# A change to a kernel

A Trainium2 kernel in raw Bass. Each change is traced through the code before it is run; then its result is given, and at the end why.

## The kernel

This version passes the check below. Parts that the changes do not touch are left out, as marked.

~~~python
from contextlib import ExitStack
import numpy as np
import concourse.bass as bass
from concourse import mybir
F32 = mybir.dt.float32
ALU = mybir.AluOpType
ACT = mybir.ActivationFunctionType
AX = mybir.AxisListType.X
P = 128
TC = 512
NJ = TC // P
LN_EPS = 1e-5
RMS_EPS = float(np.finfo(np.float32).eps)
A_FLOOR = 1e-4
# ... lines 15 to 23 left out
class Queue:
    def __init__(self):
        self.items, self.seen = [], {}
    def put(self, make, after=(), done=None, n=1):
        waits = []
        for t in after:
            if t is None:
                continue
            sem, value = t
            if self.seen.get(sem.name, 0) < value:
                self.seen[sem.name] = value
                waits.append(t)
        self.items.append((waits, make, done.sem if done else None, n))
        return done.up(n) if done else None
# ... lines 38 to 44 left out
def block_kernel(nc, x, w_in, w_x, w_dt, b_dt, a_log, bc_bias, bc_norm, freqs, d_skip, w_out,
                 ln1_g, ln1_b, w1, b1, ln2_g, ln2_b, w2, b2, ident_in, tri_in, out, rows_dram):
    T, DM = x.shape
    KD = DM // P
    E = w_out.shape[1] * P
    KE = E // P
    NS = a_log.shape[2]
    NF = NS // 2
    HID = w1.shape[2]
    KH = HID // P
    NCH = T // TC
    PER_BATCH = NCH // 2
    HALF = TC // 2
    NROW = 2 * NS + 2
# ... lines 59 to 65 stand in the diff
    PI = 3.1415925
    with ExitStack() as ctx:
        total = [0]
        def sb(name, shape, dt=F32):
            total[0] += int(np.prod(shape[1:])) * 4
            return ctx.enter_context(nc.sbuf_tensor(name, shape, dt))
        def psum(name):
            return ctx.enter_context(nc.psum_tensor(name, [P, 512], F32))
        def count(name):
            return Count(ctx.enter_context(nc.semaphore(name)))
        ident = sb("ident", [P, P])
        tri = sb("tri", [P, P])
        ones = sb("ones", [P, P])
        w_in_sb = sb("w_in_sb", [P, KD, 2 * E])
        w_x_sb = sb("w_x_sb", [P, KE, 2 * NS + 2])
        w_out_sb = sb("w_out_sb", [P, KE, DM])
        w1_sb = sb("w1_sb", [P, KD, HID])
        w2_sb = sb("w2_sb", [P, KH, DM + 1])
        w_dt_sb = sb("w_dt_sb", [P, KE])
        b_dt_sb = sb("b_dt_sb", [P, KE])
        d_sb = sb("d_sb", [P, KE])
        a_sb = sb("a_sb", [P, KE, NS])
# ... lines 88 to 90 left out
        ln1_g_sb = sb("ln1_g_sb", [P, KD])
        ln1_b_sb = sb("ln1_b_sb", [P, KD])
        b1_sb = sb("b1_sb", [P, KH])
        ln2_g_sb = sb("ln2_g_sb", [P, KH])
        ln2_b_sb = sb("ln2_b_sb", [P, KH])
        sum_w2 = sb("sum_w2", [P, DM])
        bias_w2 = sb("bias_w2", [P, DM])
# ... lines 98 to 100 left out
        tern = sb("tern", [P, 4])
        stage = sb("stage", [P, NJ, DM])
# ... lines 103 to 109 left out
        wide = sb("wide", [P, KE * TC])
        dt = sb("dt", [P, DT_SLOTS, TC])
        ssm = sb("ssm", [P, NJ, 2 * NS + 2])
        mdt = sb("mdt", [P, NJ])
        before = sb("before", [P, 2, NJ + 1])
# ... lines 115 to 118 left out
        bc = sb("bc", [P, NJ, NS, 2])
        bc_sq = sb("bc_sq", [P, NJ, NS, 2])
        ms = sb("ms", [P, NJ, 2])
        rms = sb("rms", [P, NJ, 2])
        rope_a = sb("rope_a", [P, NJ, NF, 2])
        rope_b = sb("rope_b", [P, NJ, NF, 2])
        lam_e = sb("lam_e", [P, NJ])
        lam_bc = sb("lam_bc", [P, TC])
# ... lines 127 to 138 stand in the diff
        yg = sb("yg", [P, KE, TC])
        x2 = sb("x2", [P, NJ, DM])
        h_t = sb("h_t", [P, KD, TC])
        sq = sb("sq", [P, 2, HALF])
        stats2 = sb("stats2", [P, NJ, 6])
        mv2 = sb("mv2", [P, NJ, 2])
        rstd2 = sb("rstd2", [P, NJ])
        newton2 = sb("newton2", [P, 2 * NJ])
# ... lines 147 to 158 stand in the diff
                 "c_ffn c_res c_store c_stat2 c_rstd2_a c_rstd2 c_blast c_bstate c_lamld c_setup").split()
        k = {name: count(name) for name in names}
        c_piece = [count(f"c_piece{n}") for n in range(NS)]
        pe, act, dve, pool, sp = (Queue() for _ in range(5))
        free_banks = [(i, None) for i in range(4)]
        def take():
            assert free_banks, "no bank is free here"
            return free_banks.pop(0)
# ... lines 167 to 184 stand in the diff
        dve.put(lambda e: e.memset(rows_tm[:, :, :], 0.0), done=k["c_setup"])
        consts_set = dve.put(lambda e: e.memset(inv_e[:, :], 1.0 / E), done=k["c_setup"])
        act.put(lambda e: e.preload_act_table_set(SCAN_TABLE))
        a_exp = act.put(lambda e: e.activation(a_sb[:, :, :], a_sb[:, :, :], ACT.Exp), (loaded,), k["c_actprep"])
        a_ready = dve.put(lambda e: e.tensor_scalar(a_sb[:, :, :], a_sb[:, :, :], -1.0, -A_FLOOR, ALU.mult, ALU.min),
                          (a_exp, loaded), k["c_wprep"])
        f0 = act.put(lambda e: e.activation(ang[:, 0, :], freq_sb[:, :], ACT.Abs), (), k["c_actprep"])
        f1 = act.put(lambda e: e.activation(ang[:, 1, :], ang[:, 0, :], ACT.Exp, scale=-1.0), (f0,), k["c_actprep"])
        f2 = act.put(lambda e: e.activation(ang[:, 2, :], ang[:, 1, :], ACT.Ln, bias=1.0), (f1,), k["c_actprep"])
# ... lines 194 to 241 stand in the diff
        def rsqrt(var, y, tmp, eps, scale, after, c_a, c_d):
            t1, t2 = tmp
            yield 1
            a = act.put(lambda e: e.activation(t1, var, ACT.Ln, bias=eps[:, :], scale=scale), after, c_a)
            a = act.put(lambda e: e.activation(y, t1, ACT.Exp, scale=-0.5), (a,), c_a)
            eps_v = LN_EPS if eps is ln_eps else RMS_EPS
            yield 1
            dve.put(lambda e: e.tensor_tensor(t1, y, y, ALU.mult), (a,), c_d)
            d = dve.put(lambda e: e.tensor_scalar(t2, var, scale, eps_v, ALU.mult, ALU.add), (a,), c_d)
            d = dve.put(lambda e: e.tensor_tensor(t1, t1, t2, ALU.mult), (d,), c_d)
# ... lines 252 to 257 stand in the diff
            for j in range(NJ):
                t = dve.put(lambda e, j=j: e.bn_stats(stats[:, j, :], stage[:, j, :]), (S[c]["x"],), k["c_stat"])
# ... lines 260 to 266 stand in the diff
                            (r,), k["c_norm"])
            S[c]["xn"] = t
        def transpose_x(c):
            S[c]["xt"] = []
            for i in range(KD):
                b, fr = take()
                for j in range(NJ):
                    t = pe.put(lambda e, i=i, j=j, b=b: e.transpose(psum_f[b][:, j * P:(j + 1) * P],
                                                                   stage[:, j, i * P:(i + 1) * P], ident[:, :]),
                               (S[c]["xn"], fr, loaded), k["c_xt"])
                S[c]["xt"].append((b, t))
# ... lines 278 to 284 left out
        def project_x(c):
            S[c]["proj"] = []
            for m in range(KE):
                b, fr = take()
# ... lines 289 to 295 left out
            for m, (b, t) in enumerate(S[c]["proj"]):
                xs, free = free_slots.pop(0)
# ... lines 298 to 303 left out
        def project_z(c):
            S[c]["zproj"] = []
            for j in range(NJ):
                b, fr = take()
# ... lines 308 to 322 left out
        def project_dt(c):
            b, fr = take()
# ... lines 325 to 330 left out
            yield 1
            b, fr = take()
            for j in range(NJ):
                for m in range(KE):
                    t = pe.put(lambda e, j=j, m=m, b=b: e.matmul(
                        psum_f[b][:, j * NROW:(j + 1) * NROW], slots[:, S[c]["xs", m], j * P:(j + 1) * P], w_x_sb[:, m, :],
                        start=m == 0, stop=m == KE - 1), (fr,), k["c_ssm"])
            S[c]["ssm_pe"] = t
            S[c]["ssm"] = (b, t)
        def slot(c, m):
            return (KE * c + m) % DT_SLOTS
        def softplus_dt(c):
# ... lines 343 to 365 stand in the diff
            for j in range(NJ):
                for m in range(KE):
                    t = pe.put(lambda e, j=j, m=m: e.matmul(psum_f[b][:, at + j:at + j + 1],
                                                            dt[:, slot(c, m), j * P:(j + 1) * P], inv_e[:, :],
                                                            start=m == 0, stop=m == KE - 1),
                               (S[c]["dt"], fr), k["c_mdt"])
            R["mdt_pe"] = t
            S[c]["mdt"] = t
        def sums_dt(c):
# ... lines 375 to 390 left out
        def bc_norms(c):
# ... lines 392 to 396 left out
            bias = bc_bias_sb[:, :, :].rearrange("p n a -> p (n a)").unsqueeze(1).broadcast_to([P, NJ, 2 * NS])
# ... lines 398 to 412 left out
        def angles(c):
# ... lines 414 to 416 left out
            fr = freq_sb[:, :].unsqueeze(1).broadcast_to([P, NJ, NF])
# ... lines 418 to 438 left out
        def sines(c):
# ... lines 440 to 442 left out
        def rope(c):
# ... lines 444 to 466 left out
            d = dve.put(lambda e: e.tensor_reduce(newton[:, 0:NJ], bc_sq[:, :, :, 0], AX, ALU.add), (d,), cd)
            d = dve.put(lambda e: e.tensor_scalar(rows_tm[:, :, NCB], newton[:, 0:NJ], -1.0, None, ALU.mult), (d,),
                        cd)
            d = dve.put(lambda e: e.tensor_scalar(lam_e[:, :], lam_e[:, :], 1.0, None, ALU.add), (S[c]["lam_a"],), cd)
# ... lines 471 to 473 left out
            R["rope"] = R["lam_free"] = S[c]["rope"] = d
        def transpose_rows(c):
            b, fr = take()
            for j in range(NJ):
                t = pe.put(lambda e, j=j, b=b: e.transpose(psum_f[b][:, j * P:(j + 1) * P], rows_tm[:, j, :],
                                                          ident[:, :]), (S[c]["rope"], fr), k["c_rowt"])
            R["gt"] = t
            yield 1
            t = act.put(lambda e: e.copy(rows_sb[0:NROW, :], psum_f[b][0:NROW, :]), (t, R.get("row_st"), R.get(("sq", 1))),
                        k["c_row_ev"])
            give(b, t)
            R["row_st"] = S[c]["row_st"] = sp.put(lambda e: e.dma_start(rows_dram[c], rows_sb[0:NROW, :]), (t,),
                                                 k["c_row_st"], 16)
        def load_lam(c):
            for dst, row in ((lam_bc, LAM), (ncb_bc, NCB)):
                t = sp.put(lambda e, dst=dst, row=row: e.dma_start(dst[:, :], rows_dram[c][row, :].partition_broadcast(P)),
                           (S[c]["row_st"], R.get("wq")), k["c_lamld"], 16)
            S[c]["lam"] = t
        def load_pieces(c):
            for i in range(NS // 2):
# ... lines 494 to 500 stand in the diff
                (S[c]["row_st"], R.get(("u", n // 2)), R.get(("p", n // 2)), R.get("b_last")), c_piece[n], 16)
        def make_wq(c, m):
            cd = k["c_wq"]
            d_ = dt[:, slot(c, m), :]
            xs = S[c]["xs", m]
            (ws, w_free), (qs, q_free) = free_slots.pop(0), free_slots.pop(0)
# ... lines 507 to 579 stand in the diff
            nxt = after_pair(c, m, i, U_AHEAD)
# ... lines 581 to 594 stand in the diff
                                                       ident[:, :], start=j == 0, stop=False, is_transpose=True,
                                                       skip_group_check=True),
                               (S[c][f"q{m}"], R.get("gate")), k["c_y"])
                free_slots.append((S[c]["qs", m], (t,)))
# ... lines 599 to 608 stand in the diff
            R["b_last"] = dve.put(lambda e: e.tensor_copy(b_last[:, :], bcb[:, :, 0, TC - 1]), after, k["c_blast"])
        def gate(c, m):
            R["gate"] = S[c][f"gate{m}"] = dve.put(
                lambda e: e.tensor_tensor(gated[:, :, :], psum_y[:, :].rearrange("p (j e) -> p j e", j=NJ),
                                          zs[:, :, m * P:(m + 1) * P], ALU.mult),
                (S[c][f"y{m}"], S[c]["zs"], R.get("gt")), k["c_gate"])
        def transpose_gated(c, m):
            b, fr = take()
            for j in range(NJ):
                t = pe.put(lambda e, j=j, b=b: e.transpose(psum_f[b][:, j * P:(j + 1) * P], gated[:, j, :],
                                                          ident[:, :]), (S[c][f"gate{m}"], fr), k["c_gt"])
# ... lines 620 to 622 left out
            give(b, t)
            S[c]["yg"] = t
        def load_residual(c):
            S[c]["res"] = sp.put(lambda e: e.dma_start(x2[:, :, :], x[c * TC:(c + 1) * TC, :].rearrange(
                "(j p) d -> p j d", p=P)), (R.get("x2_free"),), k["c_xres"], 16)
        def project_out(c):
            S[c]["outp"] = []
            for h in range(NJ // 2):
                b, fr = take()
                for j2 in range(2):
                    j = 2 * h + j2
# ... lines 634 to 640 stand in the diff
        def minus_mean_rstd(after):
            d = dve.put(lambda e: e.tensor_tensor(nmr[:, :], mv2[:, :, 0], rstd2[:, :], ALU.mult), after,
                        k["c_rstd2"])
            return dve.put(lambda e: e.tensor_scalar(nmr[:, :], nmr[:, :], -1.0, None, ALU.mult), (d,), k["c_rstd2"])
        def attn_norm(c):
            for j in range(NJ):
                b, t = S[c]["outp"][j // 2]
                d = dve.put(lambda e, j=j, b=b: e.bn_stats(stats2[:, j, :],
                                                          psum_f[b][:, (j % 2) * DM:(j % 2 + 1) * DM]), (t,),
# ... lines 650 to 686 left out
        def transpose_h(c):
            S[c]["ht"] = []
            for i in range(KD):
                b, fr = take()
# ... lines 691 to 697 left out
            for i, (b, t) in enumerate(S[c]["ht"]):
                t = act.put(lambda e, i=i, b=b: e.activation(h_t[:, i, :], psum_f[b][:, :], ACT.Identity,
                                                             scale=ln1_g_sb[:, i:i + 1], bias=ln1_b_sb[:, i:i + 1]),
                            (t, R.get("f1")), k["c_ht_ev"])
                give(b, t)
            S[c]["h_t"] = t
        def ffn_up(c, half):
            for m in range(0, KH, 2):
                b, fr = take()
                for m2 in range(2):
                    for i in range(KD):
# ... lines 709 to 721 stand in the diff
                a2 = act.put(lambda e, part=part: e.activation(hid[:, 4 * part:4 * part + 4, :],
                                                               hid[:, 4 * part:4 * part + 4, :], ACT.Gelu), (a,),
                             k["c_gelu"])
            act.put(lambda e: e.preload_act_table_set(SCAN_TABLE))
            S[c][f"gelu{half}"] = a2
        def ffn_down(c, half):
            banks = [take() for _ in range(2)]
            def square(m):
                return act.put(lambda e, m=m: e.activation(sq[:, m % 2, :], hid[:, m, :], ACT.Square),
                               (S[c][f"gelu{half}"], R.get(("sq", m % 2)), R.get("row_st")), k["c_sq"])
            nxt = square(0)
            yield 1
            for m in range(KH):
                ts, nxt = nxt, square(m + 1) if m + 1 < KH else None
                for j in range(2):
                    b, fr = banks[j]
                    pe.put(lambda e, m=m, j=j, b=b: e.matmul(
                        psum_f[b][:, 0:DM + 1], hid[:, m, j * P:(j + 1) * P], w2_sb[:, m, :], start=m == 0,
                        stop=m == KH - 1, skip_group_check=True), (S[c][f"gelu{half}"], fr), k["c_f2"])
                    t = pe.put(lambda e, m=m, j=j, b=b: e.matmul(
                        psum_f[b][:, DM + 1:DM + 2], sq[:, m % 2, j * P:(j + 1) * P], w2_sb[:, m, DM:DM + 1],
                        start=False, stop=m == KH - 1, skip_group_check=True), (ts,), k["c_f2"])
                R[("sq", m % 2)] = t
                yield 1
            R["hid_free"] = t
            cd = k["c_ffn"]
            sl = slice(2 * half, 2 * half + 2)
            for j in range(2):
                b = banks[j][0]
                d = dve.put(lambda e, j=j, b=b: e.tensor_copy(mv2[:, 2 * half + j, :], psum_f[b][:, DM:DM + 2]),
                            (t,), cd)
            d = dve.put(lambda e: e.tensor_tensor(nmr[:, sl], mv2[:, sl, 0], mv2[:, sl, 0], ALU.mult), (d,), cd)
            d = dve.put(lambda e: e.tensor_tensor(mv2[:, sl, 1], mv2[:, sl, 1], nmr[:, sl], ALU.subtract), (d,), cd)
            d = dve.put(lambda e: e.tensor_scalar(mv2[:, sl, 1], mv2[:, sl, 1], 0.0, None, ALU.max), (d,), cd)
            d2 = dve.put(lambda e: e.tensor_scalar(nmr[:, sl], mv2[:, sl, 0], -1.0, None, ALU.mult), (d,), cd)
            r = yield from rsqrt(mv2[:, sl, 1], rstd2[:, sl], (newton2[:, 0:2], newton2[:, NJ:NJ + 2]), ln_eps,
                                 1.0, (d2,), k["c_rstd2_a"], k["c_rstd2"])
            for j in range(2):
                b, jj = banks[j][0], 2 * half + j
                d = dve.put(lambda e, b=b, jj=jj: e.scalar_tensor_tensor(
                    out=stage[:, jj, :], in0=sum_w2[:, :], scalar=nmr[:, jj:jj + 1], in1=psum_f[b][:, 0:DM],
                    op0=ALU.mult, op1=ALU.add), (r, S[c]["stage_read"]), cd)
                give(b, d)
                d = dve.put(lambda e, jj=jj: e.scalar_tensor_tensor(
                    out=stage[:, jj, :], in0=stage[:, jj, :], scalar=rstd2[:, jj:jj + 1], in1=bias_w2[:, :],
                    op0=ALU.mult, op1=ALU.add), (d,), cd)
            S[c]["o"] = d
        def last_norm(c):
# ... lines 770 to 776 left out
            for j in range(NJ):
                d = dve.put(lambda e, j=j: e.scalar_tensor_tensor(
                    out=x2[:, j, :], in0=stage[:, j, :], scalar=rstd2[:, j:j + 1], in1=x2[:, j, :], op0=ALU.mult,
                    op1=ALU.add), (r,), k["c_res"])
            R["stage_free"] = [d]
            for j in range(NJ):
                d = dve.put(lambda e, j=j: e.tensor_scalar(x2[:, j, :], x2[:, j, :], nmr[:, j:j + 1], None, ALU.add),
                            (d,), k["c_res"])
            R["x2_free"] = sp.put(lambda e: e.dma_start(out[c * TC:(c + 1) * TC, :].rearrange(
# ... lines 786 to 803 stand in the diff
            now = c * KE * NS + at
            for pos, stage_of, which in SIDE:
                if pos == at and 0 <= c + which < NCH:
                    steps = stage_of(c + which)
                    if steps is not None:
                        going.append([now, steps])
# ... lines 810 to 812 left out
                        g_[0] = now + next(g_[1])
                    except StopIteration:
                        going.remove(g_)
# ... lines 816 to 829 stand in the diff
                side(c, at)
                side(c, at + 1)
                if late_pair:
                    add_up(*late_pair)
                late_pair = (c, m, i) if c < NCH else None
        sp.put(lambda e: None, (R["x2_free"],))
        with nc.Block() as block:
            @block.sync
            def _(e):
                sp.run(e)
            @block.tensor
# ... lines 841 to 851 left out
def kernel(**inputs):
# ... lines 853 to 856 left out
    B, L, DM = x.shape
    E, NS = a["attn_A_log"].shape
    HID = a["ffn_w1"].shape[0]
# ... lines 860 to 866 left out
        "w_in": tiles(a["attn_W_in"].T),
        "w_x": tiles(a["attn_W_x"].T[:, order]),
        "w_dt": columns(a["attn_W_dt"][:, 0]),
        "b_dt": columns(a["attn_b_dt"]),
        "a_log": tiles(a["attn_A_log"]),
# ... lines 872 to 875 left out
        "w_out": tiles(a["attn_W_out"].T),
        "ln1_g": columns(a["ffn_ln1_g"]),
        "ln1_b": columns(a["ffn_ln1_b"]),
        "w1": tiles(a["ffn_w1"].T),
# ... lines 880 to 882 left out
        "w2": tiles(a["ffn_w2"].T),
# ... lines 884 to 896 left out
~~~

## The check

Each version is built for the chip and then run in the instruction-level simulator with its race detector on. The run must end, and the outputs must be finite and agree with the reference within bounds. A version can fail by a data race, a semaphore race, a deadlock, NaN or inf, wrong values, a read of memory that it has not written, or a refusal by the build. The simulator fills memory that was never written with NaN and refuses most reads of bytes that still belong to an earlier tile. The race detector takes semaphore waits and drains, with what follows from them, as order. Queue order serves between TensorE's matmuls and transposes, except in the row-tile case below; on another engine it does not order a compute instruction's write after an earlier compute instruction's read, whatever the distance. It also counts as data races, when nothing orders them, two engines on one PSUM bank and 32-partition quadrant, reads included; two matmuls from different row tiles of one tiling mode into one bank and quadrant; and two Pool instructions in which different Q7 cores both read or both write the same 16 partitions, the cores being counted from each operand's start partition. A wait on an engine's compute instruction covers its earlier compute instructions. Most reads of SBUF or PSUM bytes last written under another tensor's name are refused, padding included.

## Change 1, to the kernel above

~~~diff
--- before.py
+++ after.py
@@ -59,7 +59,9 @@
     LAM, NCB = 2 * NS, 2 * NS + 1
     DT_SLOTS = KE + 2
     N_SLOTS = 9
-    G_PAIRS, U_PAIRS = 3, 2
+    RING = 6
+    U_AHEAD = 2
+    DA_BANKS = 3
     C1 = 6.28125
     C2 = float(np.float32(int((2 * np.pi - C1) * 2 ** 20)) / 2 ** 20)
     C3 = float(2 * np.pi - C1 - C2)
@@ -127,12 +129,10 @@
         ncb_bc = sb("ncb_bc", [P, TC])
         bcb = sb("bcb", [P, NS, 2, TC])
         b_last = sb("b_last", [P, NS])
-        lead = sb("lead", [P, TC])
         r_dt = sb("r_dt", [P, TC])
         late = sb("late", [P, 1])
         slots = sb("slots", [P, N_SLOTS, TC])
-        u = sb("u", [P, U_PAIRS, 2, TC])
-        g = sb("g", [P, G_PAIRS, 2, TC])
+        ring = sb("ring", [P, RING, 2, TC])
         state = sb("state", [P, KE, NS])
         gated = sb("gated", [P, NJ, P])
         rows_tm = gated
@@ -147,12 +147,10 @@
         nmr = sb("nmr", [P, NJ])
         rows_sb = sq[:, :, :].rearrange("p a t -> p (a t)")
         hid = wide[:, :].rearrange("p (m t) -> p m t", m=KH)
-        soft = wide[:, :].rearrange("p (m t) -> p m t", m=KE)
-        psum_da = [psum(f"psum_da{i}") for i in range(2)]
-        psum_g = psum("psum_g")
+        psum_da = [psum(f"psum_da{i}") for i in range(DA_BANKS)]
         psum_y = psum("psum_y")
         psum_f = [psum(f"psum_f{i}") for i in range(4)]
-        names = ("c_const c_wprep c_actprep c_peprep c_xin c_xres c_stat c_rstd_a c_rstd c_norm c_xt c_xt_ev "
+        names = ("c_const c_const_ffn c_wprep c_actprep c_peprep c_xin c_xres c_stat c_rstd_a c_rstd c_norm c_xt c_xt_ev "
                  "c_proj c_silu c_xpl c_zproj c_zsilu c_dtp c_soft c_dt c_ssm c_mdt c_mdt_sb c_cum c_ang c_sin "
                  "c_bc c_ms c_lam_a c_rope c_rowt c_row_ev c_row_st c_wq c_da c_u c_scan c_state_p c_p_pool c_p_dve "
                  "c_y c_gate c_gt c_gt_ev c_out c_ln_a c_ln c_lnout c_x2 c_h c_ht c_ht_ev c_f1 c_up_ev c_gelu c_sq c_f2 "
@@ -167,18 +165,23 @@
         def give(i, token):
             free_banks.append((i, token))
         free_slots = [(i, None) for i in range(N_SLOTS)]
-        loads = [(ident, ident_in), (tri, tri_in), (w_in_sb, w_in), (w_x_sb, w_x), (w_out_sb, w_out),
-                 (w1_sb, w1), (w_dt_sb, w_dt), (b_dt_sb, b_dt), (d_sb, d_skip), (a_sb, a_log),
-                 (ln1_g_sb, ln1_g), (ln1_b_sb, ln1_b), (b1_sb, b1), (ln2_g_sb, ln2_g), (ln2_b_sb, ln2_b)]
+        load_x_first = sp.put(lambda e: e.dma_start(stage[:, :, :], x[0:TC, :].rearrange("(j p) d -> p j d", p=P)),
+                              (), k["c_xin"], 16)
+        loads = [(ident, ident_in), (w_in_sb, w_in), (w_x_sb, w_x), (w_dt_sb, w_dt), (b_dt_sb, b_dt),
+                 (tri, tri_in), (d_sb, d_skip), (a_sb, a_log)]
         def ap_of(t):
             return t[tuple(slice(None) for _ in t.shape)]
         for dst, src in loads:
             loaded = sp.put(lambda e, d=dst, s=src: e.dma_start(ap_of(d), s), done=k["c_const"], n=16)
-        loaded = sp.put(lambda e: e.dma_start(w2_sb[:, :, 0:DM], w2), done=k["c_const"], n=16)
         for dst, src in ((bc_bias_sb[:, :, :], bc_bias), (bc_norm_sb[:, :, :], bc_norm)):
             loaded = sp.put(lambda e, d=dst, s=src: e.dma_start(d, s.partition_broadcast(P)), done=k["c_const"], n=16)
         loaded = sp.put(lambda e: e.dma_start(freq_sb[:, :], freqs.partition_broadcast(P)), done=k["c_const"], n=16)
-        loaded = sp.put(lambda e: e.dma_start(bias_w2[:, :], b2.partition_broadcast(P)), done=k["c_const"], n=16)
+        for dst, src in ((w_out_sb, w_out), (w1_sb, w1), (ln1_g_sb, ln1_g), (ln1_b_sb, ln1_b), (b1_sb, b1),
+                         (ln2_g_sb, ln2_g), (ln2_b_sb, ln2_b)):
+            sp.put(lambda e, d=dst, s=src: e.dma_start(ap_of(d), s), done=k["c_const_ffn"], n=16)
+        sp.put(lambda e: e.dma_start(w2_sb[:, :, 0:DM], w2), done=k["c_const_ffn"], n=16)
+        loaded_ffn = sp.put(lambda e: e.dma_start(bias_w2[:, :], b2.partition_broadcast(P)),
+                            done=k["c_const_ffn"], n=16)
         ones_set = dve.put(lambda e: e.memset(ones[:, :], 1.0), done=k["c_setup"])
         dve.put(lambda e: e.memset(ln_eps[:, :], LN_EPS), done=k["c_setup"])
         dve.put(lambda e: e.memset(rms_eps[:, :], RMS_EPS), done=k["c_setup"])
@@ -194,48 +197,63 @@
         f3 = act.put(lambda e: e.activation(ang[:, 3, :], freq_sb[:, :], ACT.Relu), (), k["c_actprep"])
         freq_ready = dve.put(lambda e: e.tensor_tensor(freq_sb[:, :], ang[:, 2, :], ang[:, 3, :], ALU.add),
                              (f3,), k["c_wprep"])
-        def ternary(wt, elements, n):
-            last = freq_ready
+        def ternary(wt, elements, n, after):
             copy = wide[:, :].rearrange("p (a b) -> p a b", a=n)
-            a = act.put(lambda e: e.activation(copy, wt, ACT.Abs, accum_out=tern[:, 0:1]), (last, k_last[0]),
+            a = act.put(lambda e: e.activation(copy, wt, ACT.Abs, accum_out=tern[:, 0:1]), (loaded_ffn, after),
                         k["c_actprep"])
-            b = pe.put(lambda e: e.matmul(psum_f[0][:, 0:1], ones[:, :], tern[:, 0:1], start=True, stop=True),
-                       (a, ones_set), k["c_peprep"])
+            bank, fr = take()
+            yield 1
+            b = pe.put(lambda e: e.matmul(psum_f[bank][:, 0:1], ones[:, :], tern[:, 0:1], start=True, stop=True),
+                       (a, consts_set, fr), k["c_peprep"])
+            yield 1
             d = k["c_wprep"]
-            t = dve.put(lambda e: e.tensor_scalar(tern[:, 1:2], psum_f[0][:, 0:1], 1.0 / elements, 1e-5, ALU.mult,
+            t = dve.put(lambda e: e.tensor_scalar(tern[:, 1:2], psum_f[bank][:, 0:1], 1.0 / elements, 1e-5, ALU.mult,
                                                   ALU.max), (b,), d)
+            give(bank, t)
             t = dve.put(lambda e: e.reciprocal(tern[:, 2:3], tern[:, 1:2]), (t,), d)
             t = dve.put(lambda e: e.reciprocal(tern[:, 3:4], tern[:, 2:3]), (t,), d)
             t = dve.put(lambda e: e.tensor_scalar(copy, wt, tern[:, 2:3], MAGIC, ALU.mult, ALU.add), (t, a), d)
+            yield 1
             t = dve.put(lambda e: e.tensor_scalar(copy, copy, MAGIC, 1.0, ALU.subtract, ALU.min), (t,), d)
+            yield 1
             t = dve.put(lambda e: e.tensor_scalar(copy, copy, -1.0, tern[:, 3:4], ALU.max, ALU.mult), (t,), d)
+            yield 1
             t = dve.put(lambda e: e.tensor_tensor(copy, copy, wt, ALU.subtract), (t,), d)
-            t = dve.put(lambda e: e.tensor_tensor(wt, wt, copy, ALU.add), (t,), d)
-            k_last[0] = t
-            return t
-        k_last = [None]
-        ternary(w1_sb[:, :, :], DM * HID, KD)
-        w1_ready = k_last[0]
-        w2_ready = ternary(w2_sb[:, :, 0:DM], DM * HID, KH)
-        for m in range(KH):
-            t = dve.put(lambda e, m=m: e.tensor_scalar(wide[:, m * P:(m + 1) * P], ones[:, :], ln2_b_sb[:, m:m + 1],
-                                                       None, ALU.mult), (w2_ready,), k["c_wprep"])
-        for m in range(KH):
-            b = pe.put(lambda e, m=m: e.matmul(psum_f[1][:, 0:DM], wide[:, m * P:(m + 1) * P], w2_sb[:, m, 0:DM],
-                                               start=m == 0, stop=m == KH - 1), (t,), k["c_peprep"])
-        t = dve.put(lambda e: e.tensor_tensor(bias_w2[:, :], bias_w2[:, :], psum_f[1][:, 0:DM], ALU.add), (b,),
-                    k["c_wprep"])
-        for m in range(KH):
-            t = dve.put(lambda e, m=m: e.tensor_scalar(w2_sb[:, m, 0:DM], w2_sb[:, m, 0:DM], ln2_g_sb[:, m:m + 1],
-                                                       None, ALU.mult), (b, t), k["c_wprep"])
-        t = dve.put(lambda e: e.memset(w2_sb[:, :, DM:DM + 1], 1.0 / HID), (), k["c_wprep"])
-        for m in range(KH):
-            b = pe.put(lambda e, m=m: e.matmul(psum_f[2][:, 0:DM], ones[:, :], w2_sb[:, m, 0:DM],
-                                               start=m == 0, stop=m == KH - 1), (t,), k["c_peprep"])
-        setup_done = dve.put(lambda e: e.tensor_copy(sum_w2[:, :], psum_f[2][:, 0:DM]), (b,), k["c_wprep"])
-        for i in range(3):
-            free_banks[i] = (i, setup_done)
-        start_after = (loaded, setup_done, consts_set)
+            yield 1
+            return dve.put(lambda e: e.tensor_tensor(wt, wt, copy, ALU.add), (t,), d)
+        def prepare_ffn(c):
+            if c:
+                return
+            d = k["c_wprep"]
+            t = yield from ternary(w1_sb[:, :, :], DM * HID, KD, None)
+            yield 1
+            t = yield from ternary(w2_sb[:, :, 0:DM], DM * HID, KH, t)
+            yield 1
+            for m in range(KH):
+                t2 = dve.put(lambda e, m=m: e.tensor_scalar(wide[:, m * P:(m + 1) * P], ones[:, :],
+                                                            ln2_b_sb[:, m:m + 1], None, ALU.mult), (t,), d)
+            yield 1
+            bank, fr = take()
+            for m in range(KH):
+                b = pe.put(lambda e, m=m: e.matmul(psum_f[bank][:, 0:DM], wide[:, m * P:(m + 1) * P],
+                                                   w2_sb[:, m, 0:DM], start=m == 0, stop=m == KH - 1), (t2, fr),
+                           k["c_peprep"])
+            yield 2
+            t = dve.put(lambda e: e.tensor_tensor(bias_w2[:, :], bias_w2[:, :], psum_f[bank][:, 0:DM], ALU.add), (b,),
+                        d)
+            for m in range(KH):
+                t = dve.put(lambda e, m=m: e.tensor_scalar(w2_sb[:, m, 0:DM], w2_sb[:, m, 0:DM], ln2_g_sb[:, m:m + 1],
+                                                           None, ALU.mult), (b, t), d)
+                if m % 2:
+                    yield 1
+            t = dve.put(lambda e: e.memset(w2_sb[:, :, DM:DM + 1], 1.0 / HID), (), d)
+            for m in range(KH):
+                b = pe.put(lambda e, m=m: e.matmul(psum_f[bank][:, 0:DM], ones[:, :], w2_sb[:, m, 0:DM],
+                                                   start=m == 0, stop=m == KH - 1), (t,), k["c_peprep"])
+            yield 2
+            t = dve.put(lambda e: e.tensor_copy(sum_w2[:, :], psum_f[bank][:, 0:DM]), (b,), d)
+            give(bank, t)
+            R["ffn_ready"] = t
         S = [dict() for _ in range(NCH)]
         def first(c):
             return c % PER_BATCH == 0
@@ -252,6 +270,9 @@
             d = dve.put(lambda e: e.tensor_scalar(t1, t1, -0.5, 1.5, ALU.mult, ALU.add), (d,), c_d)
             return dve.put(lambda e: e.tensor_tensor(y, y, t1, ALU.mult), (d,), c_d)
         def load_x(c):
+            if c == 0:
+                S[c]["x"] = load_x_first
+                return
             S[c]["x"] = sp.put(lambda e: e.dma_start(stage[:, :, :], x[c * TC:(c + 1) * TC, :].rearrange(
                 "(j p) d -> p j d", p=P)), tuple(R.get("stage_free", ())), k["c_xin"], 16)
         def norm_x(c):
@@ -260,7 +281,7 @@
             for j in range(NJ):
                 t = dve.put(lambda e, j=j: e.bn_aggr(mv[:, j, :], stats[:, j, :]), (t,), k["c_stat"])
             r = yield from rsqrt(mv[:, :, 1], rstd[:, :], (newton[:, 0:NJ], newton[:, NJ:]), ln_eps, 1.0,
-                                 (t,) + start_after, k["c_rstd_a"], k["c_rstd"])
+                                 (t, consts_set), k["c_rstd_a"], k["c_rstd"])
             for j in range(NJ):
                 t = dve.put(lambda e, j=j: e.tensor_scalar(stage[:, j, :], stage[:, j, :], mv[:, j, 0:1],
                                                            rstd[:, j:j + 1], ALU.subtract, ALU.mult),
@@ -343,23 +364,24 @@
             b, t = S[c]["dtp"]
             ca = k["c_soft"]
             for m in range(KE):
-                a = act.put(lambda e, m=m: e.activation(soft[:, m, :], psum_f[b][:, :], ACT.Abs,
-                                                        scale=w_dt_sb[:, m:m + 1], bias=b_dt_sb[:, m:m + 1]),
-                            (t, R.get("hid_free")), ca)
-            a = act.put(lambda e: e.activation(soft, soft, ACT.Exp, scale=-1.0), (a,), ca)
-            a = act.put(lambda e: e.activation(soft, soft, ACT.Ln, bias=1.0), (a,), ca)
-            for m in range(KE):
+                z, free = free_slots.pop(0)
+                second = slots[:, z, :]
+                a = act.put(lambda e, m=m, second=second: e.activation(second, psum_f[b][:, :], ACT.Abs,
+                                                                       scale=w_dt_sb[:, m:m + 1],
+                                                                       bias=b_dt_sb[:, m:m + 1]),
+                            (t,) + (free or ()), ca)
+                a = act.put(lambda e, second=second: e.activation(second, second, ACT.Exp, scale=-1.0), (a,), ca)
+                yield 1
+                a = act.put(lambda e, second=second: e.activation(second, second, ACT.Ln, bias=1.0), (a,), ca)
                 a = act.put(lambda e, m=m: e.activation(dt[:, slot(c, m), :], psum_f[b][:, :], ACT.Relu,
                                                         scale=w_dt_sb[:, m:m + 1], bias=b_dt_sb[:, m:m + 1]),
                             (t, R.get("wq"), R.get("mdt_pe")), ca)
-            give(b, a)
-            S[c]["soft"] = a
-            yield 1
-            for m in range(KE):
-                t = dve.put(lambda e, m=m: e.tensor_tensor(dt[:, slot(c, m), :], dt[:, slot(c, m), :], soft[:, m, :],
-                                                           ALU.add), (S[c]["soft"],), k["c_dt"])
-            S[c]["dt"] = t
-            R["soft_free"] = t
+                if m == KE - 1:
+                    give(b, a)
+                yield 1
+                S[c]["dt"] = S[c]["dt", m] = d = dve.put(lambda e, m=m, second=second: e.tensor_tensor(
+                    dt[:, slot(c, m), :], dt[:, slot(c, m), :], second, ALU.add), (a,), k["c_dt"])
+                free_slots.append((z, (d,)))
         def mean_dt(c):
             b, fr = S[c]["sums"] = take()
             at = 0
@@ -494,7 +516,7 @@
                 load_piece(c, 2 * i)
                 load_piece(c, 2 * i + 1)
                 if c and i + 1 < NS // 2:
-                    yield 2
+                    yield 1
         def load_piece(c, n):
             S[c][f"piece{n}"] = sp.put(
                 lambda e: e.dma_start(bcb[:, n, :, :], rows_dram[c][2 * n:2 * n + 2, :].partition_broadcast(P)),
@@ -507,73 +529,70 @@
             S[c]["ws", m], S[c]["qs", m] = ws, qs
             dve.put(lambda e: e.tensor_copy(xp_last[:, c % 2, m:m + 1], slots[:, xs, TC - 1:TC]),
                     (S[c]["xp"], R.get("wq")), cd)
-            after = (S[c]["lam"], S[c]["dt"], S[c]["xp"], R.get("wq"))
-            d = dve.put(lambda e: e.tensor_tensor(lead[:, :], lam_bc[:, :], d_, ALU.mult), after, cd)
-            d = dve.put(lambda e: e.tensor_tensor(r_dt[:, :], d_, lead[:, :], ALU.subtract), (d,), cd)
+            after = (S[c]["lam"], S[c]["dt", m], S[c]["xp"], R.get("wq"))
+            w_, q_, x_ = slots[:, ws, :], slots[:, qs, :], slots[:, xs, :]
+            d = dve.put(lambda e: e.tensor_tensor(w_, lam_bc[:, :], d_, ALU.mult), after + (w_free or ()), cd)
+            d = dve.put(lambda e: e.tensor_tensor(r_dt[:, :], d_, w_, ALU.subtract), (d,), cd)
             if not first(c):
                 t = dve.put(lambda e: e.tensor_tensor(late[:, :], r_dt[:, 0:1], xp_last[:, (c - 1) % 2, m:m + 1],
                                                       ALU.mult), (d,), cd)
                 S[c][f"state{m}"] = dve.put(lambda e: e.scalar_tensor_tensor(
                     out=state[:, m, :], in0=b_last[:, :], scalar=late[:, :], in1=state[:, m, :], op0=ALU.mult,
                     op1=ALU.add), (t, R["b_last"], R.get(("state_pool", m)), R.get(("state_dve", m))), cd)
-            d = dve.put(lambda e: e.tensor_tensor(lead[:, 0:TC - 1], lead[:, 0:TC - 1], r_dt[:, 1:TC], ALU.add),
+            yield 1
+            d = dve.put(lambda e: e.tensor_tensor(w_[:, 0:TC - 1], w_[:, 0:TC - 1], r_dt[:, 1:TC], ALU.add), (d,), cd)
+            S[c][f"w{m}"] = d = dve.put(lambda e: e.tensor_tensor(w_, w_, x_, ALU.mult), (d,), cd)
+            yield 1
+            dve.put(lambda e: e.memset(q_[:, TC - 1:TC], 0.0), q_free or (), cd)
+            d = dve.put(lambda e: e.tensor_tensor(q_[:, 0:TC - 1], ncb_bc[:, 0:TC - 1], r_dt[:, 1:TC], ALU.mult),
                         (d,), cd)
-            yield 1
-            d = dve.put(lambda e: e.tensor_tensor(slots[:, ws, :], lead[:, :], slots[:, xs, :], ALU.mult),
-                        (d,) + (w_free or ()), cd)
-            S[c][f"w{m}"] = d
-            t = dve.put(lambda e: e.memset(lead[:, TC - 1:TC], 0.0), (d,), cd)
-            d = dve.put(lambda e: e.tensor_tensor(lead[:, 0:TC - 1], ncb_bc[:, 0:TC - 1], r_dt[:, 1:TC], ALU.mult),
-                        (t,), cd)
-            d = dve.put(lambda e: e.scalar_tensor_tensor(out=slots[:, qs, :], in0=lead[:, :], scalar=d_sb[:, m:m + 1],
-                                                         in1=slots[:, xs, :], op0=ALU.add, op1=ALU.mult),
-                        (d,) + (q_free or ()), cd)
+            d = dve.put(lambda e: e.scalar_tensor_tensor(out=q_, in0=q_, scalar=d_sb[:, m:m + 1], in1=x_, op0=ALU.add,
+                                                         op1=ALU.mult), (d,), cd)
             R["wq"] = S[c][f"q{m}"] = d
             free_slots.append((xs, (d, S[c]["ssm_pe"])))
-        made_u = [0]
-        U_AHEAD, G_AHEAD = 1, 1
         def after_pair(c, m, i, n):
             at = (c * KE + m) * (NS // 2) + i + n
             return (at // (KE * NS // 2), at // (NS // 2) % KE, at % (NS // 2)) if at < NCH * KE * NS // 2 else None
         def pair_no(c, m, i):
             return (c * KE + m) * (NS // 2) + i
+        def da_bank(c, m, i, a):
+            return (2 * pair_no(c, m, i) + a) % DA_BANKS
         def make_da(c, m, i):
             for a in range(2):
-                S[c]["da", m, i, a] = act.put(lambda e, a=a: e.activation(
-                    psum_da[a][:, :], dt[:, slot(c, m), :], ACT.Exp, scale=a_sb[:, m, 2 * i + a:2 * i + a + 1]),
-                    (S[c]["dt"], R.get(("da_free", a)), a_ready), k["c_da"])
+                b = da_bank(c, m, i, a)
+                S[c]["da", m, i, a] = act.put(lambda e, a=a, b=b: e.activation(
+                    psum_da[b][:, :], dt[:, slot(c, m), :], ACT.Exp, scale=a_sb[:, m, 2 * i + a:2 * i + a + 1]),
+                    (S[c]["dt", m], R.get(("da_free", b)), a_ready), k["c_da"])
         def make_u(c, m, i):
-            ub = made_u[0] % U_PAIRS
-            made_u[0] += 1
+            rs = pair_no(c, m, i) % RING
             wb = slots[:, S[c]["ws", m], :].unsqueeze(1).broadcast_to([P, 2, TC])
-            t = pool.put(lambda e: e.tensor_tensor(u[:, ub, :, :], wb, bcb[:, 2 * i:2 * i + 2, 0, :], ALU.mult),
-                         (S[c][f"w{m}"], S[c][f"piece{2 * i}"], S[c][f"piece{2 * i + 1}"], R.get(("u_free", ub))),
+            t = pool.put(lambda e: e.tensor_tensor(ring[:, rs, :, :], wb, bcb[:, 2 * i:2 * i + 2, 0, :], ALU.mult),
+                         (S[c][f"w{m}"], S[c][f"piece{2 * i}"], S[c][f"piece{2 * i + 1}"], R.get(("ring_free", rs))),
                          k["c_u"])
             R[("u", i)] = S[c]["u", m, i] = t
-            S[c]["ub", m, i] = ub
             if i == NS // 2 - 1:
                 free_slots.append((S[c]["ws", m], (t,)))
         def scan_pair(c, m, i):
-            n0, ub, gb = 2 * i, S[c]["ub", m, i], pair_no(c, m, i) % G_PAIRS
+            n0, rs = 2 * i, pair_no(c, m, i) % RING
             tu = S[c]["u", m, i]
             on_dve = i in DVE_PAIRS
             for a in range(2):
                 n = n0 + a
                 ta = S[c]["da", m, i, a]
                 init = 0.0 if first(c) else state[:, m, n:n + 1]
-                dst = psum_g[:, :] if on_dve else g[:, gb, a, :]
-                ts = dve.put(lambda e, a=a, dst=dst, init=init: e.tensor_tensor_scan(
-                    dst, psum_da[a][:, :], u[:, ub, a, :], init, ALU.mult, ALU.add),
-                    (ta, tu, S[c].get(f"state{m}"), R.get(("g_free", gb)), R.get("psum_g") if on_dve else None),
+                b = da_bank(c, m, i, a)
+                dst = psum_da[b][:, :] if on_dve else ring[:, rs, a, :]
+                ts = dve.put(lambda e, a=a, b=b, dst=dst, init=init: e.tensor_tensor_scan(
+                    dst, psum_da[b][:, :], ring[:, rs, a, :], init, ALU.mult, ALU.add),
+                    (ta, tu, S[c].get(f"state{m}")),
                     k["c_scan"])
-                R["da_free", a] = ts
+                R["da_free", b] = ts
                 if on_dve:
-                    dve.put(lambda e, n=n: e.tensor_copy(state[:, m, n:n + 1], psum_g[:, TC - 1:TC]), (ts,),
+                    dve.put(lambda e, n=n, b=b: e.tensor_copy(state[:, m, n:n + 1], psum_da[b][:, TC - 1:TC]), (ts,),
                             k["c_p_dve"])
-                    tp = dve.put(lambda e, a=a, n=n: e.tensor_tensor(g[:, gb, a, :], psum_g[:, :],
+                    tp = dve.put(lambda e, a=a, b=b, n=n: e.tensor_tensor(ring[:, rs, a, :], psum_da[b][:, :],
                                                                     bcb[:, n, 1, :], ALU.mult), (ts,), k["c_p_dve"])
-                    R["state_dve", m] = R["psum_g"] = tp
-            R["u_free", ub] = ts
+                    R["state_dve", m] = R["da_free", b] = tp
             nxt = after_pair(c, m, i, 1)
             if nxt:
                 make_da(*nxt)
@@ -581,14 +600,14 @@
             if nxt:
                 make_u(*nxt)
             if not on_dve:
-                tc = pool.put(lambda e: e.tensor_copy(state[:, m, n0:n0 + 2], g[:, gb, :, TC - 1]), (ts,),
+                tc = pool.put(lambda e: e.tensor_copy(state[:, m, n0:n0 + 2], ring[:, rs, :, TC - 1]), (ts,),
                               k["c_p_pool"])
-                tp = pool.put(lambda e: e.tensor_tensor(g[:, gb, :, :], g[:, gb, :, :], bcb[:, n0:n0 + 2, 1, :],
+                tp = pool.put(lambda e: e.tensor_tensor(ring[:, rs, :, :], ring[:, rs, :, :], bcb[:, n0:n0 + 2, 1, :],
                                                         ALU.mult), (tc,), k["c_p_pool"])
                 R["state_pool", m] = tp
             R["p", i] = S[c]["p", m, i] = tp
         def add_up(c, m, i):
-            gb = pair_no(c, m, i) % G_PAIRS
+            rs = pair_no(c, m, i) % RING
             if i == 0:
                 for j in range(NJ):
                     t = pe.put(lambda e, j=j: e.matmul(psum_y[:, j * P:(j + 1) * P], slots[:, S[c]["qs", m], j * P:(j + 1) * P],
@@ -599,10 +618,10 @@
             for a in range(2):
                 for j in range(NJ):
                     t = pe.put(lambda e, a=a, j=j: e.matmul(psum_y[:, j * P:(j + 1) * P],
-                                                            g[:, gb, a, j * P:(j + 1) * P], ident[:, :],
+                                                            ring[:, rs, a, j * P:(j + 1) * P], ident[:, :],
                                                             start=False, stop=i == NS // 2 - 1, is_transpose=True,
                                                             skip_group_check=True), (S[c]["p", m, i],), k["c_y"])
-            R["g_free", gb] = t
+            R["ring_free", rs] = t
             S[c][f"y{m}"] = t
         def save_b_last(c):
             after = tuple(S[c][f"piece{n}"] for n in range(NS)) + (R.get("wq"),)
@@ -634,7 +653,7 @@
                     for m in range(KE):
                         t = pe.put(lambda e, j=j, j2=j2, m=m, b=b: e.matmul(
                             psum_f[b][:, j2 * DM:(j2 + 1) * DM], yg[:, m, j * P:(j + 1) * P], w_out_sb[:, m, :],
-                            start=m == 0, stop=m == KE - 1), (S[c]["yg"], fr), k["c_out"])
+                            start=m == 0, stop=m == KE - 1), (S[c]["yg"], fr, loaded_ffn), k["c_out"])
                     yield 1
                 S[c]["outp"].append((b, t))
             R["outp"] = t
@@ -709,13 +728,13 @@
                         t = pe.put(lambda e, i=i, m=m, m2=m2, b=b: e.matmul(
                             psum_f[b][:, m2 * HALF:(m2 + 1) * HALF], w1_sb[:, i, (m + m2) * P:(m + m2 + 1) * P],
                             h_t[:, i, half * HALF:(half + 1) * HALF], start=i == 0, stop=i == KD - 1),
-                            (S[c]["h_t"], fr), k["c_f1"])
+                            (S[c]["h_t"], fr, R["ffn_ready"]), k["c_f1"])
                 yield 2
                 for m2 in range(2):
                     a = act.put(lambda e, m=m, m2=m2, b=b: e.activation(
                         hid[:, m + m2, :], psum_f[b][:, m2 * HALF:(m2 + 1) * HALF], ACT.Identity,
                         bias=b1_sb[:, m + m2:m + m2 + 1]),
-                        (t, R.get("hid_free"), R.get("soft_free")), k["c_up_ev"])
+                        (t, R.get("hid_free")), k["c_up_ev"])
                 give(b, a)
             R["f1"] = t
             for part in range(2):
@@ -786,18 +805,19 @@
                 "(j p) d -> p j d", p=P), x2[:, :, :]), (d,), k["c_store"], 16)
         R = {}
         SIDE = [
+            (3, prepare_ffn, 0),
             (1, lambda c: make_wq(c, 1), 0), (3, lambda c: make_wq(c, 2), 0), (5, lambda c: make_wq(c, 3), 0),
             (7, save_b_last, 0),
             (9, project_z, 0),
             (14, load_x, 1), (17, norm_x, 1), (21, transpose_x, 1), (24, project_x, 1),
             (14, load_residual, -1), (14, project_out, -1), (18, attn_norm, -1), (22, ffn_norm, -1),
             (30, transpose_h, -1),
-            (33, project_dt, 1), (36, softplus_dt, 1), (36, bc_norms, 1), (38, mean_dt, 1), (39, sums_dt, 1),
-            (40, angles, 1), (41, sines, 1), (42, rope, 1), (44, transpose_rows, 1), (46, load_lam, 1),
-            (48, load_pieces, 1),
-            (38, lambda c: ffn_up(c, 0), -1), (46, lambda c: ffn_down(c, 0), -1),
-            (55, lambda c: ffn_up(c, 1), -1), (0, lambda c: ffn_down(c, 1), -2), (11, last_norm, -2),
-            (60, lambda c: make_wq(c, 0), 1),
+            (29, project_dt, 1), (31, softplus_dt, 1), (33, bc_norms, 1), (41, mean_dt, 1), (43, sums_dt, 1),
+            (44, angles, 1), (45, sines, 1), (47, rope, 1), (49, transpose_rows, 1), (51, load_lam, 1),
+            (52, load_pieces, 1),
+            (34, lambda c: ffn_up(c, 0), -1), (43, lambda c: ffn_down(c, 0), -1),
+            (53, lambda c: ffn_up(c, 1), -1), (62, lambda c: ffn_down(c, 1), -1), (9, last_norm, -2),
+            (56, lambda c: make_wq(c, 0), 1),
         ]
         going = []
         def side(c, at):
@@ -816,14 +836,15 @@
         for at in range(KE * NS):
             side(-1, at)
         make_da(0, 0, 0)
-        make_u(0, 0, 0)
+        for i in range(U_AHEAD):
+            make_u(0, 0, i)
         late_pair = None
         for c in range(NCH + 2):
             for at in range(0, KE * NS, 2):
                 m, i = at // NS, at % NS // 2
                 if c < NCH:
                     scan_pair(c, m, i)
-                if i == 1 and 0 < c * KE + m <= NCH * KE:
+                if i == 2 and 0 < c * KE + m <= NCH * KE:
                     last = divmod(c * KE + m - 1, KE)
                     gate(*last)
                     going.append([c * KE * NS + at + 2, transpose_gated(*last)])
~~~

### Trace

1. The hunks, in order.
 - Constants: `RING = 6`, `U_AHEAD = 2`, `DA_BANKS = 3`.
 - SBUF: `lead`, `u`, `g` go and `ring` comes in; `soft` goes.
 - PSUM: 3 `psum_da` + `psum_y` + 4 `psum_f`, still 8 banks; `psum_g` goes. New semaphore `c_const_ffn`.
 - Loads are split into `loaded` and `loaded_ffn`; the first x load moves to the front.
 - Weight preparation becomes the side generator `prepare_ffn`, with banks from `take()`.
 - `norm_x` waits on `consts_set` in place of `start_after`.
 - `softplus_dt` goes per m, through `slots`.
 - `load_pieces` yields 1 instead of 2; `make_wq` computes in place in its slots.
 - `make_da`, `make_u`, `scan_pair`, `add_up` use `ring` and three banks.
 - `project_out` and `ffn_up` gain waits; `SIDE` positions move; the gate moves from `i == 1` to `i == 2`.

2. Ring. `make_u` for pair p+2 is issued in `scan_pair` of p and waits `("ring_free", rs)`. The slot was last used by pair p-4, whose `add_up` was issued in iteration p-3, so the token exists. The scan writes `ring[:, rs, a, :]` over its own input after waiting `tu`. That wait also carries the PE release, so dropping `g_free` is covered.

3. Da banks. Pair p uses banks 2p and 2p+1 mod 3. The a=0 write for p+1 lands on the bank of pair p-1, a=1, and its a=1 write on that of pair p, a=0. Both `da_free` tokens are set before `make_da(*nxt)`. On DVE pairs the token becomes `tp`, later than the state copy, so one wait covers both reads. The scan has one PSUM input and one SBUF input with an fp32 output, within the Trainium skill's PSUM rule of at most one PSUM tensor input for VectorE.

4. Split loads. ACT waits `loaded` at `a_exp` and `loaded_ffn` in `ternary`. DVE reaches the FFN constants through `b`, which follows that ACT instruction. `project_out` waits `loaded_ffn`. Each wait uses the full count of its semaphore, so no partial count is trusted. `freq_sb` on DVE is covered by later c_stat waits on DVE instructions. These close.

5. `prepare_ffn`. The `SIDE` positions and the hid view suggest KE=4, NS=16, KH=8. It runs at chunk 0 from position 3 to about 26, and `ffn_up` first runs at chunk 1, position 34, waiting `R["ffn_ready"]`. `wide` is not shared with softplus any more. It holds a bank from 18 to 26, while `project_x(1)` starts at 24 and wants four. Whether that trips the assert depends on yields in the left-out lines 289 to 295; it stays open.

6. Slots, nine of them. After `make_wq(c,3)` starts at 5, eight are held, since xs2 is returned first. At 24, five are held and `project_x` makes nine at most. At 26 `make_u` returns ws1, so softplus at 31 makes nine again. It takes one slot at a time and returns it in the segment that takes the next, so the pool does not run dry.

7. `b_last`. `save_b_last` at 7 is put before the final segment of `make_wq(c,3)`, so `R["wq"]` is an older token. The state update that reads `b_last` was put at 5. At 6 the `w_` add follows it on DVE, and the multiply waits that add's count, which covers the read. No fault there.

8. dt reuse. softplus writes the slot of (c,0) at 36 and of (c,1) at 38. Later `make_da` waits on scans that follow those exps order the ACT reads, and `R["wq"]` and `R["mdt_pe"]` order DVE and PE.

9. The moved positions and shared `sq`. `rows_sb = sq[:, :, :].rearrange(...)`, so the row evacuation overwrites both `sq` halves on NROW = 34 partitions. Formerly `transpose_rows` at 44 evacuated at 45, before `ffn_down(c,0)` began at 46. Now `transpose_rows` is at 49, evacuating at 50 after its `yield 1`, while `ffn_down(c,0)` begins at 43. Are they still apart?

10. `ffn_down` by hand. At 43 `square(0)` is put. At 44, m=0: `square(1)` and PE on `sq[:, 0]`. At 49, m=5: `square(6)` into half 0, PE on half 1, `R[("sq", 1)]` set to that PE token. At 50, m=6: `square(7)` into half 1, PE on half 0, which sets `("sq", 0)`. At 51, m=7: PE reads half 1. So the evacuation at 50 falls inside the loop.

11. What orders it? `act.put(lambda e: e.copy(rows_sb[0:NROW, :], ...), (t, R.get("row_st"), R.get(("sq", 1))), ...)`. Here `t` is the row transpose, put on PE at 49 before the m=6 matmuls; `("sq", 1)` is the m=5 token. Neither covers the m=6 read of half 0. The m=7 matmul waits only `ts`, the c_sq count of `square(7)`, and nothing on c_row_ev. In ACT queue order the copy follows `square(7)`, so it writes partitions 0..33 of half 1 while PE may be reading them. PE and ACT have no wait between these accesses.

12. Could the order in `going` save it? Were the transpose handled first at 50, `square(6)` would already stand in half 0 with its m=6 matmul still to be put, and the copy would overwrite that. Either order conflicts. It needs chunk c-1 and chunk c+1 together, c from 1 to NCH-2, so NCH at least 3; T is not printed, but the carry between chunks within a batch implies more than one per batch, hence NCH of four or more.

13. Remaining moves. `ffn_down(c,1)` from 62 finishes at 73, position 9, where `last_norm` starts behind it in the list, the same spacing as 0 and 11. `ffn_up(c,1)` first evacuates at 55, after `hid_free` is set at 52. The gate at 52 follows the row transpose at 49 and waits `R["gt"]`.

14. Weighing: the unordered ACT copy into `sq` against PE reads of the squares exists on every schedule, and the race detector should report it. Wrong LayerNorm variances would come of it too, but behind the race. A bank assert in step 5 is only possible. The forecast is a data race on `sq`/`rows_sb`.

Verdict before the run: it fails with a data race (chance of passing: 6 in 100).

### Result

The version failed with a data race.

~~~text
PsumBankConflict: PSUM bank conflict (core 0): DVE READ(psum_y) and the earlier PE WRITE(psum_y) both use PSUM bank 3, partitions 0-31, and nothing orders them: the earlier instruction is PE instruction #156 and engine DVE is only synchronized with PE instructions through #136.
Prior Instruction I-901 :  PE Matmult out=[dt.float32@psum_y_set+384:[[512, 128], [1, 128]]] in=[dt.float32@ident_set:[[128, 128], [1, 128]], dt.float32@ring_set+2944:[[6144, 128], [1, 128]]] start_tensor_calc=False stop_tensor_calc=False is_transpose=True tile_size=(128, 128) tile_position=(0, 0)  update:S[c_y]++1
Current Instruction I-15012 : DVE TensorTensor wait:S[c_rowt]>=4 out=[dt.float32@gated_set:[[512, 128], [1, 512]]] in=[dt.float32@psum_y_set:[[512, 128], [1, 512]], dt.float32@zs_set:[[2048, 128], [512, 4], [1, 128]]] op=AluOpType.mult  update:S[c_gate]++1
~~~

## Trying a fix

The prior PE write, #156, is the last transpose of pair 8: `ring_set+2944` is slot 2, a=1, j=3. The current DVE instruction is `gate(0, 0)`. Its PE knowledge stops at #136, the end of `y0`; eight `prepare_ffn` matmuls and twelve instructions of `add_up(0, 1, 0)` follow. `i == 2` puts the gate in iteration 10, after iteration 9 put that overwrite, which found no new `R["gate"]`. The gate must be put first: only `i == 1` fits. The same slip, an overwrite put before its last reader: `load_pieces` with `yield 1` loads pair 5 at 57, but its last multiply is put at 58; `yield 2` keeps step. The `rows_sb` overwrite of steps 9 to 12 needs another home: `r_dt`, idle between `make_wq(c,3)` and 56, behind `R["wq"]`.

~~~diff
--- before.py
+++ after.py
@@ -146,5 +146,5 @@
         newton2 = sb("newton2", [P, 2 * NJ])
         nmr = sb("nmr", [P, NJ])
-        rows_sb = sq[:, :, :].rearrange("p a t -> p (a t)")
+        rows_sb = r_dt
         hid = wide[:, :].rearrange("p (m t) -> p m t", m=KH)
         psum_da = [psum(f"psum_da{i}") for i in range(DA_BANKS)]
@@ -502,5 +502,5 @@
             R["gt"] = t
             yield 1
-            t = act.put(lambda e: e.copy(rows_sb[0:NROW, :], psum_f[b][0:NROW, :]), (t, R.get("row_st"), R.get(("sq", 1))),
+            t = act.put(lambda e: e.copy(rows_sb[0:NROW, :], psum_f[b][0:NROW, :]), (t, R.get("row_st"), R.get("wq")),
                         k["c_row_ev"])
             give(b, t)
@@ -517,5 +517,5 @@
                 load_piece(c, 2 * i + 1)
                 if c and i + 1 < NS // 2:
-                    yield 1
+                    yield 2
         def load_piece(c, n):
             S[c][f"piece{n}"] = sp.put(
@@ -845,5 +845,5 @@
                 if c < NCH:
                     scan_pair(c, m, i)
-                if i == 2 and 0 < c * KE + m <= NCH * KE:
+                if i == 1 and 0 < c * KE + m <= NCH * KE:
                     last = divmod(c * KE + m - 1, KE)
                     gate(*last)
~~~

The gate again precedes the next `start=True` matmul, which waits on it. Pieces load at 52+2i, after the last multiply at 48+2i and before `make_u` at 60+2i. `make_wq` reaches `r_dt` through `lam`, which follows the row store. No space is added. The risk is the bank count: gated transposes return to 4, 20, 36 and 52, and around 52 four banks are likely held. Left-out lines may hide another fault, but a pass is likelier. Chance of passing: 77 in 100.

The patched version passed the check.

The run passes: the gate before the next group's first matmul cures the reported conflict. It does not prove the `yield 2` or `r_dt` hunks apart, and the patched version was not run on a chip. Given up are the later gate and the denser piece loads. "only `i == 1` fits" holds only while `late_pair` stays; by the printed lines, holding back `add_up` of pair 0 until after the gate, still ahead of that of pair 1, would also do.

## Why change 1 failed

The deciding rule: a wait taken with `R.get("gate")` orders PE only after a gate already put, and the gate's wait on `S[c][f"y{m}"]` does not reach the next group's writes. Two engines on one bank and quadrant with no order is a data race by the check; by the Trainium skill's PSUM page the chip raises `PSUM_COLLISION` where two such accesses meet in time. Before the change the gate at i == 1 was put just before `add_up(c, m, 0)`. A chip run would be harmed: the new group can overwrite the sum before it is read (not run).

The trace in hindsight. The outcome was reached by a wrong cause: the trace blamed `sq`/`rows_sb`, the message names `psum_y`. Step 1 listed the gate's move; step 13 checked only `R["gt"]` and never set the gate against `add_up`.

Step 14 is false in "The forecast is a data race on `sq`/`rows_sb`": the first conflict is `psum_y`, already in chunk 0, before the `sq` overlap, which needs c of at least 1.

The `sq` overlap of steps 9 to 12 does follow from the printed lines, though no run showed it; the patched version lacks it, since `rows_sb` is now `r_dt`. Step 1 also listed the `load_pieces` yield, and no step set it against the last readers of `bcb`. That overlap follows from the printed positions and was not shown by a run either.

The program was built, which settles step 5's bank assert, left open on left-out lines. Step 12's NCH of four or more is an inference.

To carry over. When a PSUM reader is moved later in a software pipeline, check that the next group's first write into that bank is still put after it, because a wait taken with `R.get("gate")` holds only tokens already issued.
